# A change to a kernel

A Trainium2 kernel in raw Bass. Each change is traced through the code before it is run; then its result is given, and at the end why.

## The inputs

From the reference program:

~~~python
kernel_name = 'mk_macaron_d1_jaxref_r8_eb19ef'
_drawn_inputs = setup_inputs
def setup_inputs(seed: int=0):
    np.random.seed(seed)
    _w = jnp.asarray
    def _L0_attn_setup():
        import jax, jax.numpy as jnp
        import numpy as np
        B, T, C, H = (4, 256, 128, 16)
        D = C // H
        SCALE = float(np.sqrt(C / H))
        key = jax.random.key(seed)
        ks = jax.random.split(key, 6)
        s = 0.02
        return {'X': jax.random.normal(ks[0], (B, T, C), dtype=jnp.float32), 'Wq': jax.random.normal(ks[1], (C, C), dtype=jnp.float32) * s, 'Wk': jax.random.normal(ks[2], (C, C), dtype=jnp.float32) * s, 'Wv': jax.random.normal(ks[3], (C, C), dtype=jnp.float32) * s, 'Wo': jax.random.normal(ks[4], (C, C), dtype=jnp.float32) * s, 'bo': jax.random.normal(ks[5], (C,), dtype=jnp.float32) * s}
    _L0_attn_in = _L0_attn_setup()
    def _L0_ffn_setup():
        import jax, jax.numpy as jnp
        import numpy as np
        BLOCK = 16
        _GRID = jnp.array([0.0, 0.5, 1.0, 1.5, 2.0, 3.0, 4.0, 6.0], dtype=jnp.float32)
        _MID = jnp.array([0.25, 0.75, 1.25, 1.75, 2.5, 3.5, 5.0], dtype=jnp.float32)
        def fp4_quant_dequant(x):
            shape = x.shape
            xb = x.reshape(shape[:-1] + (shape[-1] // BLOCK, BLOCK))
            scale = jnp.max(jnp.abs(xb), axis=-1, keepdims=True) / 6.0
            scale = jnp.maximum(scale, jnp.float32(1e-12))
            xn = xb / scale
            idx = jnp.searchsorted(_MID, jnp.abs(xn))
            q = _GRID[idx] * jnp.sign(xn) * scale
            return q.reshape(shape)
        def fp4_linear(x, w):
            xq = fp4_quant_dequant(x)
            wq = fp4_quant_dequant(w)
            return jnp.einsum('bsk,nk->bsn', xq, wq)
        key = jax.random.key(seed)
        k1, k2, k3, k4 = jax.random.split(key, 4)
        H, I = (128, 352)
        x = jax.random.normal(k1, (4, 512, H), dtype=jnp.float32)
        w_gate = jax.random.normal(k2, (I, H), dtype=jnp.float32) * 0.02
        w_up = jax.random.normal(k3, (I, H), dtype=jnp.float32) * 0.02
        w_down = jax.random.normal(k4, (H, I), dtype=jnp.float32) * 0.02
        return {'x': x, 'w_gate': w_gate, 'w_up': w_up, 'w_down': w_down}
    _L0_ffn_in = _L0_ffn_setup()
    _d = {'L0_attn_X': _L0_attn_in['X'], 'L0_attn_Wq': _L0_attn_in['Wq'], 'L0_attn_Wk': _L0_attn_in['Wk'], 'L0_attn_Wv': _L0_attn_in['Wv'], 'L0_attn_Wo': _L0_attn_in['Wo'], 'L0_attn_bo': _L0_attn_in['bo'], 'L0_ffn_w_gate': _L0_ffn_in['w_gate'], 'L0_ffn_w_up': _L0_ffn_in['w_up'], 'L0_ffn_w_down': _L0_ffn_in['w_down']}
    _x0 = _d['L0_attn_X']
    _d['L0_attn_X'] = jax.random.normal(jax.random.fold_in(jax.random.key(seed), 1), (16, 256, 128), dtype=_x0.dtype)
    del _x0
    return _d
def setup_inputs(seed=0):
    import zlib
    import numpy as np
    out = dict(_drawn_inputs(seed))
    spreads = {}
    factors = {'L0_attn_Wq': 8.0,
     'L0_attn_Wk': 8.0,
     'L0_attn_Wv': 7.223,
     'L0_attn_Wo': 7.073,
     'L0_ffn_w_gate': 5.66,
     'L0_ffn_w_up': 5.501,
     'L0_ffn_w_down': 5.522}
    for name, (base, spread) in spreads.items():
        noise = np.random.default_rng([zlib.crc32(name.encode()), seed]).standard_normal(out[name].shape)
        drawn = base * np.exp(spread * noise) if base else spread * noise
        out[name] = jnp.asarray(drawn.astype(out[name].dtype))
    for name, factor in factors.items():
        out[name] = (out[name] * factor).astype(out[name].dtype)
    return out
~~~

## The kernel

This version passes the check below. Parts that the changes do not touch are left out, as marked.

~~~python
from contextlib import ExitStack
import numpy as np
import concourse.bass as bass
from concourse import mybir
F32 = mybir.dt.float32
BF16 = mybir.dt.bfloat16
I16 = mybir.dt.int16
ALU = mybir.AluOpType
ACT = mybir.ActivationFunctionType
AX_X = mybir.AxisListType.X
P = 128
T = 256
NT = T // P
H = 16
D = 8
BLOCK = 16
HG = 4
GROUPS = H // HG
CHUNKS = 3 * GROUPS
PARTS = 3
QROWS = PARTS * PARTS * D
SROWS = QROWS + PARTS
VW = 32
EPS = 1e-5
NEG = -1.0e30
SCALE_MIN = 1e-12
BELOW_ONE = float(np.float32(1.0) - np.float32(2.0) ** -24)
EXP_BITS = 0x4080
MAGIC_MUL, MAGIC_ADD = 48.0, 80.0
QSTEPS = 8
QEXPS = 6
FFN_LAG = {step: lag for lag, steps in enumerate((
# ... lines 33 to 37 left out
)) for step in steps.split()}
FFN_ORDER = "xT lnS hq lnA lnE xq gu0 xr hr h0 hT0 gu1 lnN hT1 dn h1".split()
FFN_UNROLL = 2
ATT_LAG = {step: lag for lag, steps in enumerate((
    "lnS lnA lnE",
    "lnN xT bias stack qk split",
    "v S0 S1 S2 S3 S4 S5 S6 S7",
    "S8 S9 S10 S11 nmS nm ST0",
    "ST1 ST2 ST3 ST4 ST5 AV0 ST6 ST7 AV1 ST8 ST9 ST10 ST11 AV2",
    "AV3 oT0 oT1 yT",
    "wo",
)) for step in steps.split()}
ATT_ORDER = """
ST1 ST2 S8 lnN AV3 S9 v S10 ST3 xT wo S11 nmS ST4 ST5 AV0 ST6 oT0 ST7 bias nm stack S0 qk AV1
split S1 S2 ST8 ST9 lnS S3 oT1 ST10 lnA S4 lnE ST11 S5 yT ST0 S6 AV2 S7
""".split()
ATT_UNROLL = 3
FFN_TO_ATT = [0, 0, 1, 0, 1, 0, 1, 0, 1, 1, 1, 1]
ATT_TO_FFN = [0, 0, 0, 1, 0, 1, 0, 1, 0, 1, 1]
assert sorted(FFN_ORDER) == sorted(FFN_LAG) and sorted(ATT_ORDER) == sorted(ATT_LAG)
ATT_BANK = {"xT": "at0", "qk": "at0", "v": "at1", "nm": "at1", "oT0": "at0", "oT1": "at1", "yT": "at1", "wo": "at1"}
ATT_BANK.update({f"S{c}": f"s{c % 2}" for c in range(CHUNKS)})
ATT_BANK.update({f"ST{c}": f"st{c % 2}" for c in range(CHUNKS)})
ATT_BANK.update({f"AV{g}": f"ot{g % 2}" for g in range(GROUPS)})
SERIES = {k: (k, 0, 1) for k in ("xT", "qk", "v", "nm", "yT", "wo")}
# ... lines 63 to 66 left out
def count(step, b):
    name, n, length = SERIES[step]
    return name, length * b + n + 1
# ... lines 70 to 82 left out
def first(b, n):
    return isinstance(b, int) and b < n
def wait_apart(eng, semaphore, n, passed):
    eng.wait_ge(semaphore, n)
    if not isinstance(n, int):
        eng.sem_inc(passed, 1)
class Pipeline:
    def __init__(self, order, lag, unroll, batches, steps):
        self.order, self.lag, self.unroll, self.batches, self.steps = order, lag, unroll, batches, steps
        depth = max(lag.values())
        self.start = depth + 1
        self.end = self.start + (batches - self.start) // unroll * unroll
        self.stop = batches + depth
    def iteration(self, it, turn):
        for name in self.order:
            b = it - self.lag[name]
            if name in self.steps and not (isinstance(it, int) and not 0 <= b < self.batches):
                self.steps[name](b, (turn - self.lag[name]) % self.unroll, it)
    def peeled(self, its):
        for it in its:
            self.iteration(it, it)
    def loop(self, eng):
        with eng.Fori(self.start, self.end - self.unroll + 1, self.unroll) as i:
            for u in range(self.unroll):
                self.iteration(i + u, self.start + u)
def all_phases(eng, ffn1, att, ffn2, done=0):
    ffn1.peeled(range(done, ffn1.start))
    ffn1.loop(eng)
    hand_over(ffn1, att, FFN_TO_ATT)
    att.loop(eng)
    hand_over(att, ffn2, ATT_TO_FFN)
    ffn2.loop(eng)
    ffn2.peeled(range(ffn2.end, ffn2.stop))
def hand_over(a, b, mix):
    at = [a.end, 0]
    for n in mix:
        (a, b)[n].peeled([at[n]])
        at[n] += 1
    assert at == [a.stop, b.start]
def macaron_kernel(nc, X, Wq, Wk, Wv, Wo, bo, Wg, Wu, Wd, out):
    NB, _, C = X.shape
    I = Wg.shape[0]
    KT = -(-I // P)
    KLAST = I - (KT - 1) * P
    SCALE = 1.0 / float(np.sqrt(C / H))
    LNSTEPS = 2 * NT + 1
    N_STORED = 3
    N_LOADED = 2
    assert C == P == H * D and X.shape[1] == T
    x_dram = X.rearrange("b (j p) c -> p b j c", p=P)
    out_dram = out.rearrange("b (j p) c -> p b j c", p=P)
    ctx = ExitStack()
    with ctx:
        def sb(name, shape, dt=F32):
            return ctx.enter_context(nc.sbuf_tensor(name, shape, dt))
        def sem(name):
            return ctx.enter_context(nc.semaphore(name))
        x_all = sb("x_all", [P, NB, NT, C])
        ident = sb("ident", [P, P])
        ident_bf = sb("ident_bf", [P, P], BF16)
        zeros_bf = sb("zeros_bf", [P, HG, P], BF16)
# ... lines 144 to 147 left out
        bias2 = sb("bias2", [P, NT, C])
        wqkvo = sb("wqkvo", [P, 4, C])
        wqk = sb("wqk", [P, 2, D, H])
        wguT = sb("wguT", [P, 2, I])
        wdT = sb("wdT", [P, KT, C])
        class QuantBuffers:
            def __init__(self, n, m, turns):
                self.m, self.blocks = m, m // BLOCK
                self.amax, self.inv = (sb(f"{n}_{k}", [P, m // BLOCK]) for k in ("amax", "inv"))
                self.scale = sb(f"{n}_scale", [P, turns, m // BLOCK])
                self.normed = sb(f"{n}_normed", [P, m])
                self.odd, self.exps, self.magic, self.sum = (
                    sb(f"{n}_{k}", [P, m], BF16) for k in ("odd", "exps", "magic", "sum"))
                self.grid = sb(f"{n}_grid", [P, turns, m], BF16)
                self.out = sb(f"{n}_out", [P, turns, m])
                self.step = sem(f"{n}_step")
                self.magic_ready = sem(f"{n}_magic_ready")
                self.ready = sem(f"{n}_ready")
        class NormBuffers:
            def __init__(self, n, turns):
                self.stats, self.mv = sb(f"{n}_stats", [P, NT, 6]), sb(f"{n}_mv", [P, NT, 2])
                self.var_eps, self.rstd = sb(f"{n}_var_eps", [P, NT]), sb(f"{n}_rstd", [P, NT])
                self.mean_neg = sb(f"{n}_mean_neg", [P, NT])
                self.out = sb(f"{n}_out", [P, turns, NT * C])
                self.shift = sb(f"{n}_shift", [P, NT])
                self.step = sem(f"{n}_step")
                self.rstd_ready = sem(f"{n}_rstd_ready")
                self.mean_neg_ready = sem(f"{n}_mean_neg_ready")
                self.shift_ready = sem(f"{n}_shift_ready")
                self.out_ready = sem(f"{n}_out_ready")
        wn = 3 * KT * P
        w_raw = sb("w_raw", [P, wn])
        wquant = QuantBuffers("w", wn, 1)
        fln = NormBuffers("fln", 2)
        xquant = QuantBuffers("xq", NT * C, 2)
        hquant = QuantBuffers("hq", NT * I, 2)
        f_xT = sb("f_xT", [P, 2, T])
        f_silu = sb("f_silu", [P, NT, I])
        f_h = sb("f_h", [P, NT, I])
        f_hT = sb("f_hT", [P, KT, T])
        aln = NormBuffers("aln", 1)
        a_xT = sb("a_xT", [P, T])
        qk_rest = sb("qk_rest", [P, 2 * T])
        qk_parts = sb("qk_parts", [P, ATT_UNROLL, PARTS, 2 * T], BF16)
        q_stack = sb("q_stack", [P, ATT_UNROLL, H, T], BF16)
        k_stack = sb("k_stack", [P, ATT_UNROLL, H, T], BF16)
        v_stack = sb("v_stack", [P, ATT_UNROLL, NT, H, VW])
        nm = sb("nm", [P, NT, H])
        nm_rest = sb("nm_rest", [P, NT, H])
        nm_parts = sb("nm_parts", [P, NT, PARTS, H], BF16)
        nmT = sb("nmT", [PARTS * H, ATT_UNROLL, T], BF16)
        probs = sb("probs", [P, CHUNKS, 512])
        oT = sb("oT", [P, ATT_UNROLL, GROUPS, T])
        row_inv = sb("row_inv", [P, NT, H])
        y = sb("y", [P, NT, C])
        yT = sb("yT", [P, T])
        q_dram = nc.dram_tensor("q_parts", (ATT_UNROLL, PARTS, D, H, T), BF16, kind="Internal").ap()
        k_dram = nc.dram_tensor("k_parts", (ATT_UNROLL, 2 * PARTS - 1, D, H, T), BF16, kind="Internal").ap()
        banks = [ctx.enter_context(nc.psum_tensor(f"bank{i}", [P, 512], F32)) for i in range(8)]
        s0, s1, st0, st1, ot0, ot1, at0, at1 = banks
        att_ps = {"s0": s0, "s1": s1, "st0": st0, "st1": st1, "ot0": ot0, "ot1": ot1, "at0": at0, "at1": at1}
        class FfnBanks:
            def __init__(self, gate, up, xT, hT, dn):
                self.gate, self.up, self.xT, self.hT, self.dn = gate, up, xT, hT, dn
        ffn1_ps = FfnBanks(gate=(at0, s0), up=(at1, s1), xT=st0, hT=(ot0, ot1), dn=st1)
        ffn2_ps = FfnBanks(gate=(s0, st0), up=(s1, st1), xT=ot0, hT=(ot1, at0), dn=at1)
        X_CHUNKS = [(0, 2), (2, NB)]
        x_loaded = [sem(f"x_loaded{i}") for i in range(len(X_CHUNKS))]
        w_cleared, w_loaded, wa_loaded, bias_loaded = sem("w_cleared"), sem("w_loaded"), sem("wa_loaded"), sem("bias_loaded")
        wqk_ready, consts, ones_ready, ones_stacked = sem("wqk_ready"), sem("consts"), sem("ones_ready"), sem("ones_stacked")
        wT_filled, wT_read = sem("wT_filled"), sem("wT_read")
        f_xT_filled, f_xT_read = sem("f_xT_filled"), sem("f_xT_read")
# ... lines 220 to 226 left out
        filled = {k: sem(f"{k}_filled") for k in series}
        taken = {k: sem(f"{k}_taken") for k in series}
        parts1_ready, parts2_ready, parts3_ready = (
            sem("parts1_ready"), sem("parts2_ready"), sem("parts3_ready"))
        parts_stored, stacks_loaded, bias_added = sem("parts_stored"), sem("stacks_loaded"), sem("bias_added")
# ... lines 232 to 234 left out
        CONSTS = 10
        block = ctx.enter_context(nc.Block())
        @block.sync
        def _(sp):
            def load_x(n):
                lo, hi = X_CHUNKS[n]
                sp.dma_start(x_all[:, lo:hi], x_dram[:, lo:hi]).then_inc(x_loaded[n], 16)
# ... lines 242 to 253 left out
            sp.dma_start(k_stack[QROWS:SROWS, :, :, :].rearrange("p s h t -> p (s h) t"),
                         ones[:, :].unsqueeze(1).to_broadcast([PARTS, ATT_UNROLL * H, T])).then_inc(ones_stacked, 16)
            def stack(b, s, it):
                wait_apart(sp, parts3_ready, b + 1, passed_sp)
                if not first(b, 1):
                    wait_apart(sp, stacks_loaded, 16 * N_LOADED * b, passed_sp)
                for parts, first_part, n, lo in ((q_dram, 0, PARTS, 0), (k_dram, 0, PARTS, T), (k_dram, PARTS, PARTS - 1, T)):
                    sp.dma_start(parts[s, first_part:first_part + n].rearrange("i d h t -> (d h) i t"),
                                 qk_parts[:, s, 0:n, lo:lo + T]).then_inc(parts_stored, 16)
                wait_apart(sp, parts_stored, 16 * N_STORED * (b + 1), passed_sp)
                if not first(b, ATT_UNROLL):
                    wait_apart(sp, filled["ST"], CHUNKS * (b - ATT_UNROLL + 1), passed_sp)
                part = D * H * T
                for stack, parts, apart in ((q_stack, q_dram[s], 0), (k_stack, k_dram[s], part)):
                    turns = bass.AP(parts.tensor, parts.offset, [[H * T, PARTS * D], [apart, PARTS], [1, H * T]])
                    sp.dma_start(stack[0:QROWS, s], turns).then_inc(stacks_loaded, 16)
            def load_nm(b, s, it):
                wait_apart(sp, taken["nm"], b + 1, passed_sp)
                if not first(b, ATT_UNROLL):
                    wait_apart(sp, filled["ST"], CHUNKS * (b - ATT_UNROLL + 1), passed_sp)
                sp.dma_start(q_stack[QROWS:SROWS, s, :, :], nmT[:, s, :]).then_inc(nm_loaded, 16)
            att = Pipeline(ATT_ORDER, ATT_LAG, ATT_UNROLL, NB, {"stack": stack, "nm": load_nm})
# ... lines 276 to 283 left out
        def _(pool):
# ... lines 285 to 306 left out
            def rescale(q, n, s):
                pool.wait_ge(q.step, QSTEPS * (n + 1))
                nc.gpsimd.tensor_tensor(
                    q.out[:, s, :].rearrange("p (n k) -> p n k", k=BLOCK), q.grid[:, s, :].rearrange("p (n k) -> p n k", k=BLOCK),
                    q.scale[:, s, :].unsqueeze(2).to_broadcast([P, q.blocks, BLOCK]), ALU.mult).then_inc(q.ready, 1)
            def ffn(base, ps):
                def x_rescale(b, s, it):
                    if base or not first(b, 2):
                        pool.wait_ge(f_xT_filled, b + base - 1)
                    rescale(xquant, b + base, s)
                def h_rescale(b, s, it):
                    if base or not first(b, 2):
                        pool.wait_ge(hT_filled[NT - 1], b + base - 1)
                    rescale(hquant, b + base, s)
                steps = {"lnE": lambda b, s, it: inverse_std(fln, b + base), "xr": x_rescale, "hr": h_rescale}
                return Pipeline(FFN_ORDER, FFN_LAG, FFN_UNROLL, NB, steps)
            def third_parts(b, s, it):
                pool.wait_ge(parts2_ready, b + 1)
                nc.gpsimd.tensor_tensor(qk_parts[:, s, 2, :], qk_rest[:, :], qk_parts[:, s, 1, :],
                                        ALU.subtract).then_inc(parts3_ready, 1)
            def bias(b, s, it):
                pool.wait_ge(aln.out_ready, NT * (b + 1))
                nc.gpsimd.tensor_tensor(x_all[:, b, :, :], x_all[:, b, :, :], bias2[:, :, :], ALU.add).then_inc(bias_added, 1)
            def mask(c):
                r = c % 3
                heads, stride = (2, T) if r < 2 else (HG, P)
                def f(b, s, it):
                    wait_apart(pool, taken["ST"], CHUNKS * b + c + 1, passed_pool)
                    v = probs[:, c, :].rearrange("p (h q) -> p h q", q=stride)[:, :, 0:P]
                    nc.gpsimd.affine_select(out=v, in_=v, compare_op=ALU.is_ge, fill=0.0, base=0,
                                            pattern=[[0, heads], [1, P]], channel_multiplier=-1).then_inc(masked, 1)
                return f
# ... lines 339 to 351 left out
        def _(act):
            def norm_apply(ln, turn, n, b, out_used):
                act.wait_ge(ln.shift_ready, n + 1)
                if out_used:
                    act.wait_ge(*out_used)
                for j in range(NT):
                    nc.scalar.activation(ln.out[:, turn, C * j:C * j + C], x_all[:, b, j, :], ACT.Identity,
                                         scale=ln.rstd[:, j:j + 1], bias=ln.shift[:, j:j + 1]).then_inc(ln.out_ready, 1)
            def magic(q, n):
                act.wait_ge(q.step, QSTEPS * n + QEXPS)
                nc.scalar.activation(q.magic[:, :], q.exps[:, :], ACT.Copy, scale=MAGIC_MUL, bias=MAGIC_ADD).then_inc(q.magic_ready, 1)
            def ffn(base, ps):
                def magic_weights(b, s, it):
                    if not base and first(b, 1):
                        magic(wquant, 0)
                def x_norm(b, s, it):
                    norm_apply(fln, s, b + base, b, (xquant.step, QSTEPS * (b + base - 1)) if base or not first(b, 2) else None)
                def down(b, s, it):
                    act.wait_ge(dn_filled, b + base + 1)
                    nc.scalar.copy(x_all[:, b, :, :].rearrange("p j c -> p (j c)"), ps.dn[:, 0:NT * C]).then_inc(x_ready, 1)
                def x_copy(b, s, it):
                    act.wait_ge(f_xT_filled, b + base + 1)
                    if base or not first(b, 2):
                        act.wait_ge(gu_filled[NT - 1], b + base - 1)
                    nc.scalar.copy(f_xT[:, s, :], ps.xT[:, 0:T]).then_inc(f_xT_read, 1)
                def gate_silu(j):
                    def f(b, s, it):
                        act.wait_ge(gu_filled[j], b + base + 1)
                        if base or not first(b, 1):
                            act.wait_ge(h_ready[j], b + base)
                        nc.scalar.activation(f_silu[:, j, :], ps.gate[j][:, 0:I], ACT.Silu).then_inc(silu_ready[j], 1)
                    return f
                def h_copy(j):
                    def f(b, s, it):
                        act.wait_ge(hT_filled[j], b + base + 1)
                        if base or not first(b, 1):
                            act.wait_ge(dn_filled, b + base)
                        cols = slice(P * j, P * j + P)
                        nc.scalar.copy(f_hT[:, 0:KT - 1, cols],
                                       ps.hT[j][:, 0:(KT - 1) * P].rearrange("p (t c) -> p t c", c=P)).then_inc(hT_read[j], 1)
                        nc.scalar.copy(f_hT[0:KLAST, KT - 1, cols], ps.hT[j][0:KLAST, (KT - 1) * P:KT * P]).then_inc(hT_read[j], 1)
                    return f
# ... lines 394 to 398 left out
            def wait_filled(step, b):
                k, n = count(step, b)
                act.wait_ge(filled[k], n)
                return att_ps[ATT_BANK[step]], taken[k]
            def a_norm(b, s, it):
                norm_apply(aln, 0, b, b, (filled["xT"], b) if not first(b, 1) else None)
            def a_x_copy(b, s, it):
                ps, done = wait_filled("xT", b)
                if not first(b, 1):
                    act.wait_ge(filled["v"], b)
                nc.scalar.copy(a_xT[:, :], ps[:, 0:T]).then_inc(done, 1)
            def first_parts(b, s, it):
                ps, _ = wait_filled("qk", b)
                if not first(b, ATT_UNROLL):
                    act.wait_ge(parts_stored, 16 * N_STORED * (b - ATT_UNROLL + 1))
                nc.scalar.copy(qk_parts[:, s, 0, :], ps[:, :]).then_inc(parts1_ready, 1)
            def second_parts(b, s, it):
                act.wait_ge(taken["qk"], b + 1)
                nc.scalar.copy(qk_parts[:, s, 1, :], qk_rest[:, :]).then_inc(parts2_ready, 1)
            def v_copy(b, s, it):
                ps, done = wait_filled("v", b)
                if first(b, 1):
                    act.wait_ge(consts, CONSTS)
                if not first(b, ATT_UNROLL):
                    act.wait_ge(filled["AV"], GROUPS * (b - ATT_UNROLL + 1))
                nc.scalar.copy(v_stack[:, s, :, :, 0:D],
                               ps[:, 0:T].rearrange("p (j h d) -> p j h d", j=NT, d=D)).then_inc(done, 1)
            def nm_copy(b, s, it):
                ps, done = wait_filled("nm", b)
                if not first(b, ATT_UNROLL):
                    act.wait_ge(nm_loaded, 16 * (b - ATT_UNROLL + 1))
                nc.scalar.copy(nmT[:, s, :], ps[0:PARTS * H, 0:P].bitcast(BF16)).then_inc(done, 1)
            def exp(c):
                g = c // 3
                def f(b, s, it):
                    ps, done = wait_filled(f"ST{c}", b)
                    if not first(b, 1):
                        act.wait_ge(filled["AV"], GROUPS * (b - 1) + g + 1)
                    nc.scalar.activation(probs[:, c, :], ps[:, :], ACT.Exp, scale=SCALE).then_inc(done, 1)
                return f
            def o_copy(g):
                def f(b, s, it):
                    ps, done = wait_filled(f"AV{g}", b)
                    if not first(b, 2):
                        act.wait_ge(filled["oT"], NT * (b - 1))
                    nc.scalar.copy(oT[:, s, g, :], ps[:, 0:T]).then_inc(done, 1)
                return f
            def y_copy(b, s, it):
                ps, done = wait_filled("yT", b)
                if not first(b, 1):
                    act.wait_ge(filled["wo"], b)
                nc.scalar.copy(yT[:, :], ps[:, 0:T]).then_inc(done, 1)
            ffn1, ffn2 = ffn(0, ffn1_ps), ffn(NB, ffn2_ps)
            act.wait_ge(consts, 1)
            nc.scalar.activation(f_silu[:, 0, 0:NT], half_power[:, :], ACT.Silu)
            ffn1.peeled([0, 1])
            act.wait_ge(wT_filled, 1)
            for n in range(2):
                nc.scalar.copy(wguT[:, n, :], banks[n][:, 0:I]).then_inc(wT_read, 1)
            nc.scalar.mul(wdT[:, 0:KT - 1, :], banks[3][:, 0:(KT - 1) * C].rearrange("p (t c) -> p t c", c=C), 0.5).then_inc(wT_read, 1)
            nc.scalar.mul(wdT[0:KLAST, KT - 1, :], banks[3][0:KLAST, (KT - 1) * C:KT * C], 0.5).then_inc(wT_read, 1)
# ... lines 460 to 464 left out
        def _(dve):
# ... lines 466 to 469 left out
                def wait(q, n, k):
                    dve.wait_ge(q.step, QSTEPS * n + k)
                def blocks(q, src):
                    return src.rearrange("p (n k) -> p n k", k=BLOCK)
# ... lines 474 to 507 left out
            def norm_stats(ln, n, b):
                for j in range(NT):
                    nc.vector.bn_stats(ln.stats[:, j, :], x_all[:, b, j, :]).then_inc(ln.step, 1)
            def norm_aggregate(ln, n):
                wait_apart(dve, ln.step, LNSTEPS * n + NT, passed_dve)
                if not first(n, 1):
                    wait_apart(dve, ln.shift_ready, n, passed_dve)
                for j in range(NT):
                    nc.vector.bn_aggr(ln.mv[:, j, :], ln.stats[:, j, :]).then_inc(ln.step, 1)
            def norm_variance(ln, n):
                dve.wait_ge(ln.step, LNSTEPS * n + 2 * NT)
                nc.vector.tensor_scalar(ln.var_eps[:, :], ln.mv[:, :, 1], EPS, None, ALU.add).then_inc(ln.step, 1)
            def quantise_weights(x_job):
                dve.wait_ge(w_loaded, 16 * 5)
                dve.wait_ge(w_cleared, 3)
                quantise((wquant, 0, 0, w_raw[:, :], None), x_job)
            def round_weights(x_job):
                q = wquant
                round_fp4((q, 0, 0), x_job)
                dve.wait_ge(q.step, QSTEPS)
                nc.vector.tensor_tensor(q.out[:, 0, :].rearrange("p (n k) -> p n k", k=BLOCK),
                                        q.grid[:, 0, :].rearrange("p (n k) -> p n k", k=BLOCK),
                                        q.scale[:, 0, :].unsqueeze(2).to_broadcast([P, q.blocks, BLOCK]), ALU.mult).then_inc(q.ready, 1)
            def ffn(base, ps):
                def x_stats(b, s, it):
                    if base:
                        dve.wait_ge(taken["wo"], b + 1)
                    elif isinstance(b, int):
                        for n, (lo, hi) in enumerate(X_CHUNKS):
                            if lo == b:
                                dve.wait_ge(x_loaded[n], 16)
                    norm_stats(fln, b + base, b)
                def x_job(b, s):
                    dve.wait_ge(fln.out_ready, NT * (b + base + 1))
                    return (xquant, s, b + base, fln.out[:, s, :],
                            (xquant.ready, b + base - 1) if base or not first(b, 2) else None)
                def h_job(b, s):
                    for j in range(NT):
                        dve.wait_ge(h_ready[j], b + base + 1)
                    return (hquant, s, b + base, f_h[:, :, :].rearrange("p j i -> p (j i)"),
                            (hquant.ready, b + base - 1) if base or not first(b, 2) else None)
                ahead = FFN_LAG["hq"] - FFN_LAG["xq"]
                def quantise_x(b, s, it):
                    if not base and first(b, 1):
                        quantise_weights(x_job(b, s))
                    elif first(b, ahead):
                        quantise(x_job(b, s))
                def round_x(b, s, it):
                    if not base and first(b, 1):
                        round_weights((xquant, s, b))
                    elif first(b, ahead):
                        round_fp4((xquant, s, b + base))
                def alone(b):
                    return isinstance(b, int) and b + ahead >= NB
                def quantise_both(b, s, it):
                    if alone(b):
                        quantise(h_job(b, s))
                    else:
                        quantise(h_job(b, s), x_job(b + ahead, (s + ahead) % FFN_UNROLL))
                def round_both(b, s, it):
                    if alone(b):
                        round_fp4((hquant, s, b + base))
                    else:
                        round_fp4((xquant, (s + ahead) % FFN_UNROLL, b + base + ahead), (hquant, s, b + base))
                def gate_up(j):
                    def f(b, s, it):
                        n = b + base
                        dve.wait_ge(silu_ready[j], n + 1)
                        if base or not first(b, 1):
                            dve.wait_ge(hquant.step, QSTEPS * n)
                        nc.vector.tensor_tensor(f_h[:, j, :], f_silu[:, j, :], ps.up[j][:, 0:I], ALU.mult).then_inc(h_ready[j], 1)
                    return f
# ... lines 580 to 584 left out
            def wait_filled(step, b):
                k, n = count(step, b)
                dve.wait_ge(filled[k], n)
                return att_ps[ATT_BANK[step]], taken[k]
            def a_stats(b, s, it):
                dve.wait_ge(x_ready, b + 1)
                norm_stats(aln, b, b)
            def rest(b, s, it):
                dve.wait_ge(parts1_ready, b + 1)
                if not first(b, 1):
                    dve.wait_ge(parts3_ready, b)
                nc.vector.tensor_tensor(qk_rest[:, :], att_ps[ATT_BANK["qk"]][:, :], qk_parts[:, s, 0, :],
                                        ALU.subtract).then_inc(taken["qk"], 1)
            def row_max(c):
                def f(b, s, it):
                    ps, done = wait_filled(f"S{c}", b)
                    if c == 0 and not first(b, 1):
                        dve.wait_ge(nm_step, 4 * b)
                    j, h0, n = (0, 4 * c, 4) if c < 4 else (1, 2 * (c - 4), 2)
                    nc.vector.tensor_reduce(nm[:, j, h0:h0 + n], ps[:, :].rearrange("p (h k) -> p h k", h=n), AX_X,
                                            ALU.max, negate=True).then_inc(done, 1)
                return f
            def split_max(b, s, it):
                dve.wait_ge(taken["S"], CHUNKS * (b + 1))
                if not first(b, 1):
                    dve.wait_ge(filled["nm"], b)
# ... lines 611 to 617 left out
            def normalise(j):
                def f(b, s, it):
                    ps, done = wait_filled(f"oT{j}", b)
                    v = ps[:, :].rearrange("p (h w) -> p h w", w=VW)
                    if not first(b, 1):
                        dve.wait_ge(filled["yT"], b)
                    nc.vector.reciprocal(row_inv[:, j, :], v[:, :, D]).then_inc(inv_ready, 1)
                    dve.wait_ge(inv_ready, NT * b + j + 1)
                    nc.vector.tensor_tensor(y[:, j, :].rearrange("p (h d) -> p h d", d=D), v[:, :, 0:D],
                                            row_inv[:, j, :].unsqueeze(2).to_broadcast([P, H, D]), ALU.mult).then_inc(done, 1)
                return f
            def wo_add(b, s, it):
                ps, done = wait_filled("wo", b)
                dve.wait_ge(bias_added, b + 1)
                xb = x_all[:, b, :, :].rearrange("p j c -> p (j c)")
                nc.vector.tensor_tensor(xb, ps[:, 0:NT * C], xb, ALU.add).then_inc(done, 1)
# ... lines 634 to 640 left out
        def _(pe):
# ... lines 642 to 648 left out
            for t in range(KT):
                rows = P if t < KT - 1 else KLAST
                last = nc.tensor.transpose(banks[3][0:rows, C * t:C * t + C], wt[:, 2 * KT + t, 0:rows], ident[:, :])
            last.then_inc(wT_filled, 1)
            pe.wait_ge(wT_read, 4)
            def ffn(base, ps):
                def x_transpose(b, s, it):
                    n = b + base
                    if base and first(b, 1):
                        pe.wait_ge(taken["AV"], GROUPS * NB)
                    pe.wait_ge(xquant.ready, n + 1)
                    if base or not first(b, 1):
                        pe.wait_ge(f_xT_read, n)
                    for j in range(NT):
                        last = nc.tensor.transpose(ps.xT[:, P * j:P * j + P], xquant.out[:, s, C * j:C * j + C], ident[:, :])
                    last.then_inc(f_xT_filled, 1)
                def gate_up(j):
                    def f(b, s, it):
                        n = b + base
                        if base and first(b, 1):
                            pe.wait_ge(taken["S"], CHUNKS * NB)
                            pe.wait_ge(taken["ST"], CHUNKS * NB)
                        pe.wait_ge(f_xT_read, n + 1)
                        if base or not first(b, 1):
                            pe.wait_ge(h_ready[j], n)
                        x = f_xT[:, s, P * j:P * j + P]
                        nc.tensor.matmul(ps.gate[j][:, 0:I], x, wguT[:, 0, :], start=True, stop=True)
                        nc.tensor.matmul(ps.up[j][:, 0:I], x, wguT[:, 1, :], start=True, stop=True).then_inc(gu_filled[j], 1)
                    return f
                def h_transpose(j):
                    def f(b, s, it):
                        n = b + base
                        if base and j and first(b, 1):
                            pe.wait_ge(taken["wo"], NB)
                        pe.wait_ge(hquant.ready, n + 1)
                        if base or not first(b, 1):
                            pe.wait_ge(hT_read[j], 2 * n)
                        for t in range(KT):
                            k = P if t < KT - 1 else KLAST
                            last = nc.tensor.transpose(ps.hT[j][0:k, P * t:P * t + P],
                                                       hquant.out[:, s, I * j + P * t:I * j + P * t + k], ident[:, :])
                        last.then_inc(hT_filled[j], 1)
                    return f
                def down(b, s, it):
                    n = b + base
                    if base or not first(b, 1):
                        pe.wait_ge(x_ready, n)
                    for j in range(NT):
                        pe.wait_ge(hT_read[j], 2 * (n + 1))
                        for t in range(KT):
                            k = P if t < KT - 1 else KLAST
                            last = nc.tensor.matmul(ps.dn[:, C * j:C * j + C], f_hT[0:k, t, P * j:P * j + P], wdT[0:k, t, :],
                                                    start=(t == 0), stop=False)
                        last = nc.tensor.matmul(ps.dn[:, C * j:C * j + C], ident[:, :], x_all[:, b, j, :], start=False, stop=True)
                    last.then_inc(dn_filled, 1)
                steps = {"xT": x_transpose, "dn": down}
                for j in range(NT):
                    steps.update({f"gu{j}": gate_up(j), f"hT{j}": h_transpose(j)})
                return Pipeline(FFN_ORDER, FFN_LAG, FFN_UNROLL, NB, steps)
            def bank_for(step, b, it):
                user = bank_user_before(step, it, NB)
                if user:
                    k, n = count(*user)
                    pe.wait_ge(taken[k], n)
                elif ATT_BANK[step] in ("at0", "at1", "s0", "s1"):
                    for ready in h_ready:
                        pe.wait_ge(ready, NB)
                else:
                    pe.wait_ge(x_ready, NB)
                return att_ps[ATT_BANK[step]], filled[SERIES[step][0]]
            def a_x_transpose(b, s, it):
                ps, done = bank_for("xT", b, it)
                pe.wait_ge(aln.out_ready, NT * (b + 1))
                for j in range(NT):
                    last = nc.tensor.transpose(ps[:, P * j:P * j + P], aln.out[:, 0, C * j:C * j + C], ident[:, :])
                last.then_inc(done, 1)
            def qk(b, s, it):
                ps, done = bank_for("qk", b, it)
                if first(b, 1):
                    pe.wait_ge(wqk_ready, 1)
                pe.wait_ge(taken["xT"], b + 1)
                for n in range(2):
                    last = nc.tensor.matmul(ps[:, T * n:T * n + T], wqk[:, n].rearrange("c d h -> c (d h)"), a_xT[:, :], start=True, stop=True)
                last.then_inc(done, 1)
            def v(b, s, it):
                ps, done = bank_for("v", b, it)
                pe.wait_ge(taken["xT"], b + 1)
                for j in range(NT):
                    last = nc.tensor.matmul(ps[:, C * j:C * j + C], a_xT[:, P * j:P * j + P], wqkvo[:, 2, :], start=True, stop=True)
                last.then_inc(done, 1)
# ... lines 739 to 741 left out
                def f(b, s, it):
                    ps, done = bank_for(f"S{c}", b, it)
                    if c == 0:
                        pe.wait_ge(stacks_loaded, 16 * N_LOADED * (b + 1))
                    nc.tensor.matmul(ps[:, :].rearrange("p (h k) -> p h k", h=n)[:, :, keys - P:keys], ident_bf[:, :],
                                     causal[:, 0:n, :], start=True, stop=False, skip_group_check=True)
                    for h in range(n):
                        last = nc.tensor.matmul(ps[:, keys * h:keys * h + keys], q_stack[0:QROWS, s, h0 + h, P * j:P * j + P],
                                                k_stack[0:QROWS, s, h0 + h, 0:keys], start=False, stop=(h == n - 1),
                                                skip_group_check=True)
                    last.then_inc(done, 1)
                return f
            def nm_transpose(b, s, it):
                ps, done = bank_for("nm", b, it)
                wait_apart(pe, nm_step, 4 * (b + 1), passed_pe)
                o = ps[0:PARTS * H, 0:P].bitcast(BF16)
                for j in range(NT):
                    last = nc.tensor.transpose(o[:, P * j:P * j + P], nm_parts[:, j, :, :].rearrange("p i h -> p (i h)"), ident_bf[:, :])
                last.then_inc(done, 1)
            def scores_T(c):
                g, r = c // 3, c % 3
                def f(b, s, it):
                    ps, done = bank_for(f"ST{c}", b, it)
                    if c == 0 and first(b, 1):
                        pe.wait_ge(ones_stacked, 16)
                    if c == 0:
                        pe.wait_ge(nm_loaded, 16 * (b + 1))
                    heads, k0, q0 = (range(2 * r, 2 * r + 2), 0, 0) if r < 2 else (range(HG), P, P)
                    w = T - q0
                    for n, h in enumerate(heads):
                        last = nc.tensor.matmul(ps[:, w * n:w * n + w], k_stack[0:SROWS, s, HG * g + h, k0:k0 + P],
                                                q_stack[0:SROWS, s, HG * g + h, q0:T], start=True, stop=True)
                    last.then_inc(done, 1)
                return f
            def attend(g):
                def f(b, s, it):
                    ps, done = bank_for(f"AV{g}", b, it)
                    if g == 0:
                        pe.wait_ge(taken["v"], b + 1)
                    pe.wait_ge(masked, CHUNKS * b + 3 * g + 3)
                    slot = 3 * g
                    for h in range(HG):
                        nc.tensor.matmul(ps[VW * h:VW * h + VW, 0:T], v_stack[:, s, 0, HG * g + h, :],
                                         probs[:, slot + h // 2, T * (h % 2):T * (h % 2) + T], start=True, stop=False,
                                         skip_group_check=True)
                    for h in range(HG):
                        last = nc.tensor.matmul(ps[VW * h:VW * h + VW, P:T], v_stack[:, s, 1, HG * g + h, :],
                                                probs[:, slot + 2, P * h:P * h + P], start=False, stop=True,
                                                skip_group_check=True)
                    last.then_inc(done, 1)
                return f
            def o_transpose(j):
                def f(b, s, it):
                    ps, done = bank_for(f"oT{j}", b, it)
                    pe.wait_ge(taken["AV"], GROUPS * (b + 1))
                    for g in range(GROUPS):
                        last = nc.tensor.transpose(ps[:, P * g:P * g + P], oT[:, s, g, P * j:P * j + P], ident[:, :])
                    last.then_inc(done, 1)
                return f
            def y_transpose(b, s, it):
                ps, done = bank_for("yT", b, it)
                pe.wait_ge(taken["oT"], NT * (b + 1))
                for j in range(NT):
                    last = nc.tensor.transpose(ps[:, P * j:P * j + P], y[:, j, :], ident[:, :])
                last.then_inc(done, 1)
            def wo(b, s, it):
                ps, done = bank_for("wo", b, it)
                pe.wait_ge(taken["yT"], b + 1)
                for j in range(NT):
                    last = nc.tensor.matmul(ps[:, C * j:C * j + C], yT[:, P * j:P * j + P], wqkvo[:, 3, :], start=True, stop=True)
                last.then_inc(done, 1)
# ... lines 813 to 818 left out
_INS = ["L0_attn_X", "L0_attn_Wq", "L0_attn_Wk", "L0_attn_Wv", "L0_attn_Wo", "L0_attn_bo",
        "L0_ffn_w_gate", "L0_ffn_w_up", "L0_ffn_w_down"]
def kernel(**inputs):
# ... lines 822 to 827 left out
    for name in _INS:
        a = _np.ascontiguousarray(inputs[name])
        arrays[f"in_{name}_dram"] = a
        args.append(nc.dram_tensor(f"in_{name}_dram", a.shape, _mybir.dt.from_np(a.dtype), kind="ExternalInput").ap())
    shape = inputs["L0_attn_X"].shape
    args.append(nc.dram_tensor("out_0_dram", shape, _mybir.dt.float32, kind="ExternalOutput").ap())
# ... lines 834 to 837 left out
~~~

## The check

Each version is built for the chip and then run in the instruction-level simulator with its race detector on. The run must end, and the outputs must be finite and agree with the reference within bounds. A version can fail by a data race, a semaphore race, a deadlock, NaN or inf, wrong values, a read of memory that it has not written, or a refusal by the build. The simulator fills memory that was never written with NaN and refuses most reads of bytes that still belong to an earlier tile.

## Change 1, to the kernel above

~~~diff
--- before.py
+++ after.py
@@ -41,7 +41,8 @@
 ATT_LAG = {step: lag for lag, steps in enumerate((
     "lnS lnA lnE",
     "lnN xT bias stack qk split",
-    "v S0 S1 S2 S3 S4 S5 S6 S7",
+    "v",
+    "S0 S1 S2 S3 S4 S5 S6 S7",
     "S8 S9 S10 S11 nmS nm ST0",
     "ST1 ST2 ST3 ST4 ST5 AV0 ST6 ST7 AV1 ST8 ST9 ST10 ST11 AV2",
     "AV3 oT0 oT1 yT",
@@ -51,9 +52,11 @@
 ST1 ST2 S8 lnN AV3 S9 v S10 ST3 xT wo S11 nmS ST4 ST5 AV0 ST6 oT0 ST7 bias nm stack S0 qk AV1
 split S1 S2 ST8 ST9 lnS S3 oT1 ST10 lnA S4 lnE ST11 S5 yT ST0 S6 AV2 S7
 """.split()
-ATT_UNROLL = 3
-FFN_TO_ATT = [0, 0, 1, 0, 1, 0, 1, 0, 1, 1, 1, 1]
-ATT_TO_FFN = [0, 0, 0, 1, 0, 1, 0, 1, 0, 1, 1]
+ATT_UNROLL = 4
+PART_TURNS = 2
+OT_TURNS = 2
+FFN_TO_ATT = [0, 1, 0, 1, 0, 1, 0, 1, 0, 1, 1, 1, 1]
+ATT_TO_FFN = [0, 0, 0, 1, 0, 1, 0, 1, 0, 1, 0, 1]
 assert sorted(FFN_ORDER) == sorted(FFN_LAG) and sorted(ATT_ORDER) == sorted(ATT_LAG)
 ATT_BANK = {"xT": "at0", "qk": "at0", "v": "at1", "nm": "at1", "oT0": "at0", "oT1": "at1", "yT": "at1", "wo": "at1"}
 ATT_BANK.update({f"S{c}": f"s{c % 2}" for c in range(CHUNKS)})
@@ -133,8 +136,8 @@
     out_dram = out.rearrange("b (j p) c -> p b j c", p=P)
     ctx = ExitStack()
     with ctx:
-        def sb(name, shape, dt=F32):
-            return ctx.enter_context(nc.sbuf_tensor(name, shape, dt))
+        def sb(name, shape, dt=F32, home=ctx):
+            return home.enter_context(nc.sbuf_tensor(name, shape, dt))
         def sem(name):
             return ctx.enter_context(nc.semaphore(name))
         x_all = sb("x_all", [P, NB, NT, C])
@@ -151,15 +154,15 @@
         wguT = sb("wguT", [P, 2, I])
         wdT = sb("wdT", [P, KT, C])
         class QuantBuffers:
-            def __init__(self, n, m, turns):
+            def __init__(self, n, m, turns, home=ctx):
                 self.m, self.blocks = m, m // BLOCK
-                self.amax, self.inv = (sb(f"{n}_{k}", [P, m // BLOCK]) for k in ("amax", "inv"))
-                self.scale = sb(f"{n}_scale", [P, turns, m // BLOCK])
-                self.normed = sb(f"{n}_normed", [P, m])
+                self.amax, self.inv = (sb(f"{n}_{k}", [P, m // BLOCK], F32, home) for k in ("amax", "inv"))
+                self.scale = sb(f"{n}_scale", [P, turns, m // BLOCK], F32, home)
+                self.normed = sb(f"{n}_normed", [P, m], F32, home)
                 self.odd, self.exps, self.magic, self.sum = (
-                    sb(f"{n}_{k}", [P, m], BF16) for k in ("odd", "exps", "magic", "sum"))
-                self.grid = sb(f"{n}_grid", [P, turns, m], BF16)
-                self.out = sb(f"{n}_out", [P, turns, m])
+                    sb(f"{n}_{k}", [P, m], BF16, home) for k in ("odd", "exps", "magic", "sum"))
+                self.grid = sb(f"{n}_grid", [P, turns, m], BF16, home)
+                self.out = sb(f"{n}_out", [P, turns, m], F32, home)
                 self.step = sem(f"{n}_step")
                 self.magic_ready = sem(f"{n}_magic_ready")
                 self.ready = sem(f"{n}_ready")
@@ -176,8 +179,10 @@
                 self.shift_ready = sem(f"{n}_shift_ready")
                 self.out_ready = sem(f"{n}_out_ready")
         wn = 3 * KT * P
-        w_raw = sb("w_raw", [P, wn])
-        wquant = QuantBuffers("w", wn, 1)
+        weights_only = ExitStack()
+        w_raw, wquant = sb("w_raw", [P, wn], home=weights_only), QuantBuffers("w", wn, 1, weights_only)
+        weights_only.close()
+        probs = sb("probs", [P, CHUNKS, 512])
         fln = NormBuffers("fln", 2)
         xquant = QuantBuffers("xq", NT * C, 2)
         hquant = QuantBuffers("hq", NT * I, 2)
@@ -188,7 +193,7 @@
         aln = NormBuffers("aln", 1)
         a_xT = sb("a_xT", [P, T])
         qk_rest = sb("qk_rest", [P, 2 * T])
-        qk_parts = sb("qk_parts", [P, ATT_UNROLL, PARTS, 2 * T], BF16)
+        qk_parts = sb("qk_parts", [P, PART_TURNS, PARTS, 2 * T], BF16)
         q_stack = sb("q_stack", [P, ATT_UNROLL, H, T], BF16)
         k_stack = sb("k_stack", [P, ATT_UNROLL, H, T], BF16)
         v_stack = sb("v_stack", [P, ATT_UNROLL, NT, H, VW])
@@ -196,8 +201,7 @@
         nm_rest = sb("nm_rest", [P, NT, H])
         nm_parts = sb("nm_parts", [P, NT, PARTS, H], BF16)
         nmT = sb("nmT", [PARTS * H, ATT_UNROLL, T], BF16)
-        probs = sb("probs", [P, CHUNKS, 512])
-        oT = sb("oT", [P, ATT_UNROLL, GROUPS, T])
+        oT = sb("oT", [P, OT_TURNS, GROUPS, T])
         row_inv = sb("row_inv", [P, NT, H])
         y = sb("y", [P, NT, C])
         yT = sb("yT", [P, T])
@@ -209,8 +213,8 @@
         class FfnBanks:
             def __init__(self, gate, up, xT, hT, dn):
                 self.gate, self.up, self.xT, self.hT, self.dn = gate, up, xT, hT, dn
-        ffn1_ps = FfnBanks(gate=(at0, s0), up=(at1, s1), xT=st0, hT=(ot0, ot1), dn=st1)
-        ffn2_ps = FfnBanks(gate=(s0, st0), up=(s1, st1), xT=ot0, hT=(ot1, at0), dn=at1)
+        ffn1_ps = FfnBanks(gate=(st0, s0), up=(at1, s1), xT=at0, hT=(ot0, ot1), dn=st1)
+        ffn2_ps = FfnBanks(gate=(s1, st1), up=(st0, ot0), xT=s0, hT=(ot1, at0), dn=at1)
         X_CHUNKS = [(0, 2), (2, NB)]
         x_loaded = [sem(f"x_loaded{i}") for i in range(len(X_CHUNKS))]
         w_cleared, w_loaded, wa_loaded, bias_loaded = sem("w_cleared"), sem("w_loaded"), sem("wa_loaded"), sem("bias_loaded")
@@ -259,7 +263,7 @@
                     wait_apart(sp, stacks_loaded, 16 * N_LOADED * b, passed_sp)
                 for parts, first_part, n, lo in ((q_dram, 0, PARTS, 0), (k_dram, 0, PARTS, T), (k_dram, PARTS, PARTS - 1, T)):
                     sp.dma_start(parts[s, first_part:first_part + n].rearrange("i d h t -> (d h) i t"),
-                                 qk_parts[:, s, 0:n, lo:lo + T]).then_inc(parts_stored, 16)
+                                 qk_parts[:, s % PART_TURNS, 0:n, lo:lo + T]).then_inc(parts_stored, 16)
                 wait_apart(sp, parts_stored, 16 * N_STORED * (b + 1), passed_sp)
                 if not first(b, ATT_UNROLL):
                     wait_apart(sp, filled["ST"], CHUNKS * (b - ATT_UNROLL + 1), passed_sp)
@@ -322,7 +326,7 @@
                 return Pipeline(FFN_ORDER, FFN_LAG, FFN_UNROLL, NB, steps)
             def third_parts(b, s, it):
                 pool.wait_ge(parts2_ready, b + 1)
-                nc.gpsimd.tensor_tensor(qk_parts[:, s, 2, :], qk_rest[:, :], qk_parts[:, s, 1, :],
+                nc.gpsimd.tensor_tensor(qk_parts[:, s % PART_TURNS, 2, :], qk_rest[:, :], qk_parts[:, s % PART_TURNS, 1, :],
                                         ALU.subtract).then_inc(parts3_ready, 1)
             def bias(b, s, it):
                 pool.wait_ge(aln.out_ready, NT * (b + 1))
@@ -409,12 +413,12 @@
                 nc.scalar.copy(a_xT[:, :], ps[:, 0:T]).then_inc(done, 1)
             def first_parts(b, s, it):
                 ps, _ = wait_filled("qk", b)
-                if not first(b, ATT_UNROLL):
-                    act.wait_ge(parts_stored, 16 * N_STORED * (b - ATT_UNROLL + 1))
-                nc.scalar.copy(qk_parts[:, s, 0, :], ps[:, :]).then_inc(parts1_ready, 1)
+                if not first(b, PART_TURNS):
+                    act.wait_ge(parts_stored, 16 * N_STORED * (b - PART_TURNS + 1))
+                nc.scalar.copy(qk_parts[:, s % PART_TURNS, 0, :], ps[:, :]).then_inc(parts1_ready, 1)
             def second_parts(b, s, it):
                 act.wait_ge(taken["qk"], b + 1)
-                nc.scalar.copy(qk_parts[:, s, 1, :], qk_rest[:, :]).then_inc(parts2_ready, 1)
+                nc.scalar.copy(qk_parts[:, s % PART_TURNS, 1, :], qk_rest[:, :]).then_inc(parts2_ready, 1)
             def v_copy(b, s, it):
                 ps, done = wait_filled("v", b)
                 if first(b, 1):
@@ -439,9 +443,9 @@
             def o_copy(g):
                 def f(b, s, it):
                     ps, done = wait_filled(f"AV{g}", b)
-                    if not first(b, 2):
-                        act.wait_ge(filled["oT"], NT * (b - 1))
-                    nc.scalar.copy(oT[:, s, g, :], ps[:, 0:T]).then_inc(done, 1)
+                    if not first(b, OT_TURNS):
+                        act.wait_ge(filled["oT"], NT * (b - OT_TURNS + 1))
+                    nc.scalar.copy(oT[:, s % OT_TURNS, g, :], ps[:, 0:T]).then_inc(done, 1)
                 return f
             def y_copy(b, s, it):
                 ps, done = wait_filled("yT", b)
@@ -593,7 +597,7 @@
                 dve.wait_ge(parts1_ready, b + 1)
                 if not first(b, 1):
                     dve.wait_ge(parts3_ready, b)
-                nc.vector.tensor_tensor(qk_rest[:, :], att_ps[ATT_BANK["qk"]][:, :], qk_parts[:, s, 0, :],
+                nc.vector.tensor_tensor(qk_rest[:, :], att_ps[ATT_BANK["qk"]][:, :], qk_parts[:, s % PART_TURNS, 0, :],
                                         ALU.subtract).then_inc(taken["qk"], 1)
             def row_max(c):
                 def f(b, s, it):
@@ -655,7 +659,7 @@
                 def x_transpose(b, s, it):
                     n = b + base
                     if base and first(b, 1):
-                        pe.wait_ge(taken["AV"], GROUPS * NB)
+                        pe.wait_ge(taken["S"], CHUNKS * NB)
                     pe.wait_ge(xquant.ready, n + 1)
                     if base or not first(b, 1):
                         pe.wait_ge(f_xT_read, n)
@@ -666,8 +670,8 @@
                     def f(b, s, it):
                         n = b + base
                         if base and first(b, 1):
-                            pe.wait_ge(taken["S"], CHUNKS * NB)
                             pe.wait_ge(taken["ST"], CHUNKS * NB)
+                            pe.wait_ge(taken["AV"], GROUPS * NB - 1)
                         pe.wait_ge(f_xT_read, n + 1)
                         if base or not first(b, 1):
                             pe.wait_ge(h_ready[j], n)
@@ -678,8 +682,9 @@
                 def h_transpose(j):
                     def f(b, s, it):
                         n = b + base
-                        if base and j and first(b, 1):
-                            pe.wait_ge(taken["wo"], NB)
+                        if base and first(b, 1):
+                            pe.wait_ge(taken["AV"], GROUPS * NB)
+                            pe.wait_ge(taken["oT"], NT * NB - 1)
                         pe.wait_ge(hquant.ready, n + 1)
                         if base or not first(b, 1):
                             pe.wait_ge(hT_read[j], 2 * n)
@@ -693,6 +698,8 @@
                     n = b + base
                     if base or not first(b, 1):
                         pe.wait_ge(x_ready, n)
+                    if base and first(b, 1):
+                        pe.wait_ge(taken["wo"], NB)
                     for j in range(NT):
                         pe.wait_ge(hT_read[j], 2 * (n + 1))
                         for t in range(KT):
@@ -710,7 +717,9 @@
                 if user:
                     k, n = count(*user)
                     pe.wait_ge(taken[k], n)
-                elif ATT_BANK[step] in ("at0", "at1", "s0", "s1"):
+                elif ATT_BANK[step] == "at0":
+                    pe.wait_ge(f_xT_read, NB)
+                elif ATT_BANK[step] in ("at1", "s0", "s1"):
                     for ready in h_ready:
                         pe.wait_ge(ready, NB)
                 else:
@@ -795,7 +804,7 @@
                     ps, done = bank_for(f"oT{j}", b, it)
                     pe.wait_ge(taken["AV"], GROUPS * (b + 1))
                     for g in range(GROUPS):
-                        last = nc.tensor.transpose(ps[:, P * g:P * g + P], oT[:, s, g, P * j:P * j + P], ident[:, :])
+                        last = nc.tensor.transpose(ps[:, P * g:P * g + P], oT[:, s % OT_TURNS, g, P * j:P * j + P], ident[:, :])
                     last.then_inc(done, 1)
                 return f
             def y_transpose(b, s, it):
~~~

### Trace

1. The diff, in order.
- `ATT_LAG`: `v` gets its own lag 2, and every later step moves down one.
- `ATT_UNROLL` goes 3 to 4. `PART_TURNS` and `OT_TURNS` are 2. Both hand-over lists change.
- `sb` and `QuantBuffers` take a `home`. `w_raw` and `wquant` go into `weights_only`, which is closed before `probs` and `fln` are allocated.
- `qk_parts` and `oT` get 2 slots, indexed `s % 2`.
- FFN banks: ffn1 has gate (st0, s0), up (at1, s1), xT at0. ffn2 has gate (s1, st1), up (st0, ot0), xT s0.
- Waits: parts_stored, filled["oT"], the ffn2 entry waits on `taken`, and the `bank_for` entry waits.

2. Pipeline sizes, NB=16. Attention depth is 7, start 8, end 8+8=16, stop 23. The loop takes i=8 and 12, and turn 8+u matches b%4. For the FFN, the old `ATT_TO_FFN` has five ones, so start=5, depth=4, end=15, stop=20. New `FFN_TO_ATT`: five zeros, 15 to 20; eight ones. New `ATT_TO_FFN`: seven zeros, 16 to 23; five ones. Both asserts hold.

3. Two-slot `qk_parts`: slot s=b%4, and s%2=b%2. For b=2 the copy waits parts_stored ≥ 48·1, which batch 0's three stores provide. For b=15 it waits 48·14. At b=2 all 48 are needed, and batch 1's stores cannot fill the count early, because sp waits `parts_stored, 48*(b+1)` before it goes on to the next batch. The third part is written after parts2_ready, itself behind that copy. Closed.

4. Two-slot `oT`: b=2 waits filled["oT"] ≥ 2·1, so both transposes of batch 0 are done. b=15 waits 28, batch 13. The old wait NT*(b-1) is the same number. Closed.

5. Four-slot stacks: reuse at b=4 waits filled["ST"] ≥ 12, that is batch 0. `nmT` waits nm_loaded ≥ 16 and `v_stack` waits filled["AV"] ≥ 4. Closed.

6. Space per partition: q_stack +8192, k_stack +8192, v_stack +4096, nmT +512, qk_parts −3072 (512·3·2), oT −4096. That is +13824, against roughly 24 KiB saved by overlaying the weights. Growth is negative, so the sum is skipped.

7. Which bytes does the overlay share? With KT=3, wn=1152. The weights-only buffers, in order:
- w_raw 4608, running to 4608
- amax, inv, scale 288 each, to 5472
- normed 4608, to 10080
- odd, exps, magic, sum 2304 each, to 19296
- grid 2304, to 21600
- out 4608, to 26208

After `weights_only.close()` the freed range starts again at 0. `probs` takes 12·512·4=24576 bytes. The next allocations are `fln`'s: stats 48 (24576 to 24624), mv 16, var_eps, rstd and mean_neg 8 each, then out 2·256·4=2048. So `fln.stats`, the other small `fln` buffers and most of `fln.out` lie on the last 1632 bytes of `wquant.out`, elements 744 to 1151.

8. Is that tail live while `fln` is used? `round_weights` writes `q.out[:, 0, :]` whole. PE reads it through `wt[:, 2 * KT + t, 0:rows]`, elements 768 onward, for w_down, and chunk 5 (640 to 767) for w_up. `fln` works on batches 0, 1, 2 in the same opening iterations.
- DVE: `norm_stats` writes `ln.stats` with no wait besides x_loaded. Nothing printed makes it wait for wT_filled or wT_read. For a batch after the weight rounding it overwrites elements 744 to 755 while PE may still transpose them.
- ACT: `norm_apply` writes `ln.out[:, turn, ...]`. It waits shift_ready and, for b ≥ 2, `xquant.step`. Neither follows PE's weight transposes. For batch 1 it has no out_used wait at all, yet its slot 1 overlaps the bytes DVE writes in `round_weights`.

Could a hidden line order these? `quantise` and `round_fp4` are left out, but they are unchanged. In the old layout the buffers were disjoint and no such order was needed. The printed `norm_stats` and `norm_apply` carry no wait on a weight reader. The pair stands as unordered accesses to the same SBUF bytes.

9. `probs` over the rest of the weights: the first exp waits filled["ST"], far behind wT_read on PE's own queue. PE waits `wT_read, 4`, and ACT's copies precede it. That part closes.

10. Hand-over into attention. The old order was ffn15, ffn16, att0, ffn17, att1. The new order is ffn15, att0, ffn16, att1, ffn17. In att1, PE's `a_x_transpose` for batch 0 takes at0 with no user before it (`bank_user_before` is left out, but no attention step used at0 earlier), so it waits `f_xT_read, NB`, 16. When is `x_copy` for batch 15 issued? ACT runs `ffn1.peeled([0, 1])` before the four wT_read increments, and PE waits `wT_read, 4` before any `x_transpose`. So `x_copy(0)` cannot sit in iterations 0 or 1, and its lag is at least 2. `x_copy(15)` is then in ffn17 or later.

11. On ACT, att1 (`a_x_copy` waits filled["xT"] ≥ 1) comes before ffn17. On PE, att1 waits for 16. filled["xT"] needs PE past that wait, which needs ffn17 on ACT. ACT's attention step dictionary is not printed, but `xT`, `qk`, `stack` and `split` all have lag 1. This is a cycle of waits: the run would hang here if it got that far. The old order placed ffn17 first, so its h_ready wait could be met.

12. Bank moves. ffn1 xT in at0 is freed by f_xT_read. Gate 0 in st0 is covered by x_ready ≥ 16. In ffn2, xT in s0 waits taken["S"] ≥ 192. st0, st1 and s1 wait ST and S. ot0 waits taken["AV"] ≥ 63, and AV2 of batch 15 is its last use. ot1 waits 64, and at0 waits taken["oT"] ≥ 31, after oT0 of batch 15. at1 in `down` waits taken["wo"] ≥ 16. These close.

13. Weighing. Two faults stand. The overlay conflict sits in the first few FFN iterations, between DVE or ACT writes to `fln` and PE reads (and DVE writes) of `wquant.out`, with no order at all. It rests on the freed range being reused from its start. The hang comes later, at ffn16/att1, and would be the result if the overlay were not reported first. The forecast is a data race on the tail of `wquant.out`, with deadlock as the alternative.

Verdict before the run: it fails with a data race (chance of passing: 3 in 100).

### Result

The version failed with a data race.

~~~text
RaceCondition: Single-core race (core 0)
WRITE(w_out) without proper synchronization with prior op READ(fln_var_eps) which is Pool instruction #22, but this WRITE is only synchronized with Pool instructions through #17.
Prior Instruction I-339 :  PL TensorTensor wait:S[fln_out_ready]>=2 out=[dt.float32@fln_rstd_set:[[2, 128], [1, 2]]] in=[dt.float32@fln_var_eps_set:[[2, 128], [1, 2]], dt.float32@half_power_set:[[2, 128], [1, 2]]] op=AluOpType.pow  update:S[fln_rstd_ready]++1
Current Instruction I-2896 : DVE TensorTensor wait:S[w_step]>=8 out=[dt.float32@w_out_set:[[1152, 128], [1, 1152]]] in=[dt.bfloat16@w_grid_set:[[1152, 128], [1, 1152]], dt.float32@w_scale_set:[[72, 128], [1, 72], [0, 16]]] op=AluOpType.mult  update:S[w_ready]++1
~~~

## Trying a fix

Steps 7 and 8 found this overlay: instruction I-2896 writes `w_out`, whose tail holds `fln_var_eps`, read by Pool's I-339. The tail needs an attention-only owner; `qk_rest` extends 24576 to 26624, past 26208. Steps 10 and 11 also require `FFN_TO_ATT` to put ffn17 before att1.

~~~diff
--- before.py
+++ after.py
@@ -56,5 +56,5 @@
 PART_TURNS = 2
 OT_TURNS = 2
-FFN_TO_ATT = [0, 1, 0, 1, 0, 1, 0, 1, 0, 1, 1, 1, 1]
+FFN_TO_ATT = [0, 0, 1, 0, 1, 0, 1, 0, 1, 1, 1, 1, 1]
 ATT_TO_FFN = [0, 0, 0, 1, 0, 1, 0, 1, 0, 1, 0, 1]
 assert sorted(FFN_ORDER) == sorted(FFN_LAG) and sorted(ATT_ORDER) == sorted(ATT_LAG)
@@ -184,4 +184,5 @@
         weights_only.close()
         probs = sb("probs", [P, CHUNKS, 512])
+        qk_rest = sb("qk_rest", [P, 2 * T])
         fln = NormBuffers("fln", 2)
         xquant = QuantBuffers("xq", NT * C, 2)
@@ -193,5 +194,4 @@
         aln = NormBuffers("aln", 1)
         a_xT = sb("a_xT", [P, T])
-        qk_rest = sb("qk_rest", [P, 2 * T])
         qk_parts = sb("qk_parts", [P, PART_TURNS, PARTS, 2 * T], BF16)
         q_stack = sb("q_stack", [P, ATT_UNROLL, H, T], BF16)
~~~

`rest` first writes `qk_rest` after `parts1_ready`, whose chain through `filled["qk"]` follows PE's weight transposes, so the tail is ordered. The total space is unchanged. The list keeps five zeros and eight ones, and ffn17 now supplies `f_xT_read` 16 before att1. The remaining risk lies in hidden lags: `dn` must have lag 4 for the wait on `taken["wo"]`, which the depth suggests. A pass is likely. Chance of passing: 83 in 100.

The patched version passed the check.

The run confirms the two moves together, not the `FFN_TO_ATT` hunk alone; the patched version was not run on a chip. The patch cures the overlay fault and keeps the overlay. It gives up att0 before ffn16. "The tail needs an attention-only owner" is too strong: unused padding would also keep `fln` out. That `dn` has lag 4 and that ffn17 completes `f_xT_read` were guesses at left-out lag lines in the try; the pass agrees with both.

## Why change 1 failed

Two engines touching the same bytes, at least one of them writing, need a semaphore order; the rule comes from the message and the code. The old layout kept the buffers disjoint, so no such wait was needed.

For the hand-over, a wait cannot be met by work that the same engine issues after it. The old list put ffn17 before att1; no run shows the hang.

A chip is exposed too (not run): the Trainium skill's overview says engines run independently and unsynchronised access to the same memory is a real hazard. The multiply can overwrite a variance before Pool reads it.

The trace in hindsight. Steps 7 and 8 decided it: the 1632-byte tail and the missing order between `fln` and `wquant.out`. Recounted, 26208, 24576, elements 744 to 1151 and the change of 13824 bytes all hold. One part of step 8 is false, and step 13 repeats it as "no order at all": it treats all of ACT's `fln` writes as unordered against PE's weight transposes, but ACT runs `act.wait_ge(wT_filled, 1)` after `ffn1.peeled([0, 1])`, so its writes from iteration 2 on, those for batches 2 and later among them, come after those transposes. Batch 0's writes are ordered as well: `x_job` waits for `fln.out_ready` at 2 before `round_weights` writes. Step 8 named DVE and ACT against PE and `round_weights`, while the message names a Pool read against the DVE write; `inverse_std` is left out. Step 7's "the other small `fln` buffers" takes in one too many: `shift` is allocated after `out`, past 26208. Step 7 assumed reuse from the start of the freed range; the message confirms an overlap. Steps 10 and 11 named a second fault, the wait for `f_xT_read` at 16 in att1 before ffn17. No run shows the hang. The patched version removes that order: it runs ffn15, ffn16, att0, ffn17, att1. These steps lean on the unprinted `bank_user_before` and lag lines.

To carry over. When a scope is closed early so that later buffers reuse its bytes, add up the freed range and list every later buffer that starts inside it, then find the chain of waits, or the explicit drain, that puts its first use after the old data's last one.
